# A change to a kernel

A Trainium2 kernel in raw Bass. Each change is traced through the code before it is run; then its result is given, and at the end why.

## The inputs

The reference program's inputs, by name, type and shape:

~~~text
L0_attn_hidden_states: float32 [1, 1024, 512]
L0_attn_wq: float32 [512, 512]
L0_attn_bq: float32 [512]
L0_attn_wk: float32 [512, 512]
L0_attn_bk: float32 [512]
L0_attn_wv: float32 [512, 512]
L0_attn_bv: float32 [512]
L0_attn_wl: float32 [512, 512]
L0_attn_bl: float32 [512]
L0_ffn_k0: bool [512, 512]
L0_ffn_s0: float32 []
L0_ffn_k1: bool [512, 512]
L0_ffn_s1: float32 []
L0_ffn_k2: bool [512, 512]
L0_ffn_s2: float32 []
L1_attn_Wq: float32 [512, 512]
L1_attn_Wk: float32 [512, 512]
L1_attn_Wv: float32 [512, 512]
L1_attn_Wo: float32 [512, 512]
L1_ffn_gate_w: float32 [16, 512]
L1_ffn_w_gate_up: float32 [16, 256, 512]
L1_ffn_w_down: float32 [16, 512, 128]
L1_ffn_shared_w_gate_up: float32 [1024, 512]
L1_ffn_shared_w_down: float32 [512, 512]
~~~

## The kernel

This version passes the check below. Parts that the changes do not touch are left out, as marked.

~~~python
from contextlib import ExitStack
import concourse.bass as bass
from concourse import mybir
F32 = mybir.dt.float32
# ... lines 5 to 10 stand in the diff
P = 128
D = 512
DC = D // P
T = 1024 // P
G = 4
H = 32
HD = D // H
# ... lines 18 to 24 stand in the diff
BIG = 1e30
# ... lines 26 to 52 stand in the diff
        def sem(name):
            return ctx.enter_context(nc.semaphore(name))
        banks = [ctx.enter_context(nc.psum_tensor(f"bank{i}", [P, 512], F32)) for i in range(8)]
        X = sb("X", [P, T, D], F32)
        W = sb("W", [P, 8, DC * D], F32R)
        XR = sb("XR", [P, 2 * DC * G * P], F32R)
        XT = XR[:, :].rearrange("p (a c n) -> p a c n", a=2, c=DC)
        RP = sb("RP", [P, 8192], F32R)
        FP = sb("FP", [P, 18432], F32)
        ident = sb("ident", [P, P], F32)
# ... lines 63 to 65 left out
        factor = sb("factor", [P, 2, DC], F32)
# ... lines 67 to 69 left out
        epst = sb("epst", [P, 1], F32)
        st6 = sb("st6", [P, T, 6], F32)
        mv = sb("mv", [P, T, 2], F32)
        std = sb("std", [P, T], F32)
# ... lines 74 to 79 stand in the diff
        qkrow = FP[:, 0:4096].rearrange("p (h t r) -> p h t r", h=H, t=G)
        vrow = FP[:, 4096:6144].rearrange("p (d t h) -> p d t h", d=HD, t=G)
        cx = FP[:, 4096:6144].rearrange("p (s d) -> p s d", d=HD)
        qT = FP[:, 6144:10240].rearrange("p (s h) -> p s h", h=H)
# ... lines 84 to 100 left out
        PT = FP[:, 10752:12800].rearrange("p (b w h q) -> p b w h q", b=2, w=2, h=G)
        cT = FP[:, 12800:13824]
        co = FP[:, 13824:14336]
        XT2 = XR[:, 0:2048].rearrange("p (b a c n) -> p b a c n", b=2, a=2, c=DC)
# ... lines 105 to 124 stand in the diff
        S = Ring(banks[6:8], sem("sbank_full"), sem("sbank_free"))
        x_in = [sem(f"x_in{g}") for g in range(2)]
# ... lines 127 to 133 stand in the diff
        out_done = sem("out_done")
        w_high = sem("w_high")
        w_split = sem("w_split")
# ... lines 137 to 146 left out
        stats_ready = sem("stats_ready")
# ... lines 148 to 160 left out
        ctx_ready = sem("ctx_ready")
        we_high = sem("we_high")
        we_split = sem("we_split")
# ... lines 164 to 170 stand in the diff
        def wsplit(n):
            return (W[:, 2 * n, :].rearrange("p (c n) -> p c n", c=DC), W[:, 2 * n + 1, :].rearrange("p (c n) -> p c n", c=DC))
        def window(i):
            cur, prev = i % 3, (i - 1) % 3
            if i == 0:
                return cur, 0
# ... lines 177 to 186 stand in the diff
            xin = x.rearrange("(g t p) n -> g p t n", g=2, p=P)
            sp.dma_start(X[:, 0:G, :], xin[0]).then_inc(x_in[0], 16)
            for n, w in enumerate((wq, wk, wv)):
                sp.dma_start(raw_a[n].rearrange("p (c n) -> p c n", c=DC), w.rearrange("(c p) n -> p c n", p=P)).then_inc(wa_in[n], 16)
            sp.dma_start(biasf, bias.rearrange("(a b) n -> a b n", a=1)).then_inc(bias_in, 16)
            sp.dma_start(rope[:, :, :, :], rope_c.rearrange("(t p) a d -> p t a d", p=P)).then_inc(consts_in, 16)
            sp.dma_start(factor[:, :, :], factor_c).then_inc(consts_in, 16)
            for n, s in enumerate((s0, s1, s2)):
                sp.dma_start(scales[:, n:n + 1], s.broadcast_to([P, 1])).then_inc(consts_in, 16)
            sp.dma_start(X[:, G:T, :], xin[1]).then_inc(x_in[1], 16)
            for n, k in enumerate((k0, k1, k2)):
# ... lines 198 to 227 stand in the diff
            sp.wait_ge(out_done, 16 * T)
        @block.tensor
        def _(pe):
            def product(bank, terms):
                for n, (lhs, rhs) in enumerate(terms):
                    mm = nc.tensor.matmul(bank, lhs, rhs, start=(n == 0), stop=(n == len(terms) - 1))
                return mm
            def split_terms(lhs, rhs):
                return [t for lh, ll, rh, rl in zip(*lhs, *rhs) for t in ((lh, rh), (lh, rl), (ll, rh))]
            def transpose_row(name, src):
                b = V.fill(pe, name)
                for c in range(DC):
                    mm = nc.tensor.transpose(b[:, c * P:(c + 1) * P], src[:, c * P:(c + 1) * P], ident[:, :])
                mm.then_inc(V.full, 1)
            def tokens(j):
                return [[XT[:, a, c, j * P:(j + 1) * P] for c in range(DC)] for a in range(2)]
# ... lines 244 to 248 left out
            for g in range(2):
# ... lines 250 to 260 left out
                def to_heads(ring, n, src, count):
                    A.drained(pe, ("rows", g, n, G - 1))
                    for a in range(count // 4):
                        b = ring.fill(pe, ("heads", g, n, a))
                        for m in range(4):
                            mm = nc.tensor.transpose(b[:, m * P:(m + 1) * P], src[:, 4 * a + m, :, :], ident[:, :])
# ... lines 267 to 324 left out
            def stack(name, src):
                for a in range(4):
                    b = A.fill(pe, name + (a,))
                    for m in range(4):
                        pr = 2 * (4 * a + m)
                        mm = nc.tensor.transpose(b[:, m * P:(m + 1) * P], src[:, pr:pr + 2, :], ident[:, :])
                    mm.then_inc(A.full, 1)
# ... lines 332 to 356 left out
            def key_scores(i, hg):
                r = half(hg % 2)
                for w in range(1 if i == 0 else 2):
                    b = S.fill(pe, ("keyscores", i, hg, w))
                    for m in range(4):
                        pr = 4 * (hg // 2) + m
                        mm = nc.tensor.matmul(b[:, m * P:(m + 1) * P], kS[r, pr, (i - w) % 3, :], qM[r, pr, :],
                                              start=True, stop=True)
                    mm.then_inc(S.full, 1)
            def weigh(i, hg):
# ... lines 367 to 370 left out
                for m in range(4):
                    h = 8 * (hg // 2) + 2 * m + hg % 2
                    for w in range(nw):
                        mm = nc.tensor.matmul(C.banks[h // 16][32 * (h % 4):32 * (h % 4) + 32, (h // 4 % 4) * P:(h // 4 % 4 + 1) * P],
# ... lines 375 to 383 left out
            for i in range(T):
# ... lines 385 to 397 left out
                for a in range(2):
                    pe.wait_ge(ctx_ready, 2 * i + a + 1)
                    b = V.fill(pe, ("context2", i, a))
                    for m in range(4):
                        mm = nc.tensor.transpose(b[:, m * P:(m + 1) * P], cT[:, (4 * a + m) * P:(4 * a + m + 1) * P], ident[:, :])
                    mm.then_inc(V.full, 1)
                V.drained(pe, ("context2", i, 1))
                transpose_row(("co", i), co)
                V.drained(pe, ("co", i))
                pe.wait_ge(w_split, 7)
# ... lines 408 to 457 stand in the diff
            def own(ins):
                ins.then_inc(dve, 1)
                steps[0] += 1
                v.wait_ge(dve, steps[0])
            def tt(o, a, b, op):
                return nc.vector.tensor_tensor(o, a, b, op)
            def tile_parts(j):
                return [XT[:, a, :, j * P:(j + 1) * P] for a in range(2)]
            def split_xt(name, parts):
                b = V.take(v, name)[:, :].rearrange("p (c n) -> p c n", c=DC)
                hi, lo = parts
                own(nc.vector.tensor_copy(hi, b))
                tt(lo, b, hi.bitcast(F32), ALU.subtract).then_inc(V.free, 1)
# ... lines 471 to 592 left out
            def front(i):
# ... lines 594 to 598 left out
                tt(ksp[:, :, HD:2 * HD], kf.rearrange("p (h d) -> p h d", d=HD), ksp[:, :, 0:HD], ALU.subtract).then_inc(ksp_ready, 1)
# ... lines 600 to 604 left out
            def row_maxima(i):
                n = P if i == 0 else 2 * P
                for f in range(H // 2):
                    b = V.take(v, ("rowscores", i, f))[:, :].rearrange("p (a k) -> p a k", a=2)[:, :, 0:n]
                    h = 4 * (f // 2) + f % 2
                    nc.vector.tensor_reduce(hmax[:, h:h + 3:2], b, AX, ALU.max).then_inc(V.free, 1)
                V.drained(v, ("rowscores", i, H // 2 - 1))
                m = hmax[:, :].rearrange("p (h a) -> p h a", a=1)
# ... lines 613 to 624 stand in the diff
                for a in range(2):
                    b = V.take(v, ("context2", i, a))[:, :].rearrange("p (h r) -> p h r", r=32)
                    s = hsum[:, a, :].rearrange("p (h r) -> p h r", r=1)
                    own(nc.vector.reciprocal(s, b[:, :, HD:HD + 1]))
                    tt(co[:, a * 256:(a + 1) * 256].rearrange("p (h d) -> p h d", d=HD), b[:, :, 0:HD], s.broadcast_to([P, 16, HD]),
                       ALU.mult).then_inc(V.free, 1)
                split_xt(("co", i), [XT2[:, 1, a] for a in range(2)])
                b = V.take(v, ("wo", i))
                tt(X[:, i, :], X[:, i, :], b[:, :], ALU.add).then_inc(V.free, 1)
                V.drained(v, ("wo", i))
                ins = stats(i)
                if i < T - 1:
                    ins.then_inc(dve, 1)
# ... lines 638 to 700 stand in the diff
                        steps[0] += 1
                ins.then_inc(stats_ready, 1)
                normalise(slice(g * G, g * G + G), 5 + g)
        @block.scalar
        def _(s):
            steps = [0]
            def act(o, i, func, **kw):
                return nc.scalar.activation(o, i, func, **kw)
            def high_part(n, slot, raw, arrived):
                s.wait_ge(arrived, 16)
                act(W[:, 2 * slot, :], raw, ACT.Copy).then_inc(w_high, 1)
            def roots(tiles, batch):
                s.wait_ge(stats_ready, batch + 1)
                act(std[:, tiles], mv[:, tiles, 1], ACT.Sqrt, bias=epst[:, 0:1]).then_inc(std_ready, 1)
# ... lines 715 to 741 left out
            for g in range(2):
# ... lines 743 to 745 left out
                for layer, dst in ((0, h1), (1, h2)):
                    for o in range(DC):
# ... lines 748 to 752 left out
                        act(hf[:, o % 2, :], b[:, :], ACT.Relu, scale=scales[:, layer:layer + 1]).then_inc(A.free, 1)
                roots(slice(g * G, g * G + G), 2 + g)
            high_part(6, 3, raw_c[3], wc_in[3])
            def front(i):
# ... lines 757 to 765 left out
                act(vaug[:, i % 3, :, 0:HD], b[:, :].rearrange("p (h d) -> p h d", d=HD), ACT.Copy).then_inc(A.free, 1)
                for a in range(4):
                    b = A.take(s, ("kstack", i, a))
                    act(kS[:, 4 * a:4 * a + 4, i % 3, :], b[:, :].rearrange("p (m k) -> p m k", m=4), ACT.Copy).then_inc(A.free, 1)
# ... lines 770 to 776 stand in the diff
                    front(i + 1)
                for a in range(4):
                    b = A.take(s, ("qmstack", i, a))
                    act(qM[:, 4 * a:4 * a + 4, :], b[:, :].rearrange("p (m k) -> p m k", m=4), ACT.Copy).then_inc(A.free, 1)
                for hg in range(8):
                    n = 8 * i + hg
                    if n >= 2:
                        s.wait_ge(weighed, n - 1)
# ... lines 785 to 808 stand in the diff
            nc.gpsimd.memset(ident[:, :], 0.0).then_inc(ident_ready, 1)
            p.wait_ge(ident_ready, 1)
# ... lines 811 to 816 stand in the diff
            nc.gpsimd.affine_select(out=identb[:, :], in_=identb[:, :], compare_op=ALU.not_equal, fill=1.0, base=0,
                                    pattern=[[-1, P]], channel_multiplier=1).then_inc(masks_ready, 1)
            for k, (base, step) in enumerate(((0, -1), (-1, 1), (0, -1))):
# ... lines 820 to 825 stand in the diff
            nc.gpsimd.memset(ksp[:, :, 3 * HD + 2:KS], 0.0).then_inc(pads_ready, 1)
            nc.gpsimd.memset(vaug[:, :, :, HD + 1:32], 0.0).then_inc(pool, 1)
            nc.gpsimd.memset(vaug[:, :, :, HD:HD + 1], 1.0).then_inc(pads_ready, 1)
            for i in range(T):
                for hg in range(8):
                    nw = 1 if i == 0 else 2
                    for w in range(nw):
                        S.drained(p, ("keyscores", i, hg, w))
                        pt = PT[:, hg % 2, w]
                        if w == 0:
                            ins = nc.gpsimd.affine_select(out=pt, in_=pt, compare_op=ALU.is_ge, fill=0.0, base=0,
                                                          pattern=[[0, 4], [1, P]], channel_multiplier=-1)
                        else:
# ... lines 839 to 861 stand in the diff
    import numpy as np
# ... lines 863 to 868 stand in the diff
        "wq": a["L0_attn_wq"].T, "wk": a["L0_attn_wk"].T, "wv": a["L0_attn_wv"].T,
        "bias": np.stack([a["L0_attn_bq"], a["L0_attn_bk"], a["L0_attn_bv"]]),
        "k0": a["L0_ffn_k0"], "k1": a["L0_ffn_k1"], "k2": a["L0_ffn_k2"],
# ... lines 872 to 879 stand in the diff
    for name, array in [*lay.items(), *_constants(np).items()]:
        array = np.ascontiguousarray(array)
# ... lines 882 to 887 stand in the diff
~~~

## The check

Each version is built for the chip and then run in the instruction-level simulator with its race detector on. The run must end, and the outputs must be finite and agree with the reference within bounds. A version can fail by a data race, a semaphore race, a deadlock, NaN or inf, wrong values, a read of memory that it has not written, or a refusal by the build. The simulator fills memory that was never written with NaN and refuses most reads of bytes that still belong to an earlier tile.

## Change 1, to the kernel above

~~~diff
--- before.py
+++ after.py
@@ -5,6 +5,8 @@
 F32R = mybir.dt.float32r
 BF16 = mybir.dt.bfloat16
 U8 = mybir.dt.uint8
+U32 = mybir.dt.uint32
+I32 = mybir.dt.int32
 ALU = mybir.AluOpType
 ACT = mybir.ActivationFunctionType
 AX = mybir.AxisListType.X
@@ -18,7 +20,10 @@
 KS = 64
 E = 16
 SE = 4
-NE = SE + E
+TOP = 2
+NB = T * TOP + E - 1
+WB, XB_, YB_ = 4, 3, 3
+YG = 12
 EPS = 1e-5
 SCALE = HD ** -0.5
 CONSTS = 5 * 16
@@ -26,27 +31,34 @@
 CH = 16
 NCH = P // CH
 WCOLS = DC * 2 * P + D
+TABLE = E + E * E + T + NB
+ITEMS = ([("shared", 0, e) for e in range(SE)] + [("block", b) for b in range(12)] + [("shared", 1, 0)]
+         + [("block", b) for b in range(12, 22)] + [("shared", 1, 1)] + [("block", b) for b in range(22, NB)]
+         + [("shared", 1, e) for e in range(2, SE)])
 class Ring:
     def __init__(self, banks, full, free):
         self.banks, self.full, self.free = banks, full, free
         self.number, self.taken = {}, 0
     def fill(self, pe, name):
-        n = len(self.number)
+        n, size = len(self.number), len(self.banks)
         assert name not in self.number
         self.number[name] = n
-        if n >= 2:
-            pe.wait_ge(self.free, n - 1)
-        return self.banks[n % 2]
+        if n >= size:
+            pe.wait_ge(self.free, n - size + 1)
+        return self.banks[n % size]
+    def filled(self, engine, name):
+        n = self.number[name]
+        engine.wait_ge(self.full, n + 1)
+        return self.banks[n % len(self.banks)]
     def take(self, engine, name):
         n = self.number[name]
         assert n == self.taken, (name, n, self.taken)
         self.taken += 1
-        engine.wait_ge(self.full, n + 1)
-        return self.banks[n % 2]
+        return self.filled(engine, name)
     def drained(self, engine, name):
         engine.wait_ge(self.free, self.number[name] + 1)
-def build(nc, x, wq, wk, wv, bias, k0, k1, k2, s0, s1, s2, aq, ak, av, ao, gate, wgu, wd, sgu, sd,
-          rope_c, factor_c, select_c, rank_c, out):
+def build(nc, x, wq, wk, wv, bias, k0, k1, k2, s0, s1, s2, aq, ak, av, ao, gate, experts, shared,
+          rope_c, factor_c, table_c, out, xs, ys):
     with ExitStack() as ctx:
         def sb(name, shape, dt):
             return ctx.enter_context(nc.sbuf_tensor(name, shape, dt))
@@ -74,6 +86,12 @@
         rstd = sb("rstd", [P, T], F32)
         small = sb("small", [P, 4, CH], F32)
         hmax = sb("hmax", [P, H], F32)
+        before = sb("before", [P, P], BF16)
+        onesb = sb("onesb", [P, P], BF16)
+        picked = sb("picked", [P, T + 1, E], BF16)
+        slots = sb("slots", [P, TOP, T], U32)
+        owner = sb("owner", [1, NB + 1], I32)
+        share = sb("share", [P, TOP, T], F32)
         hsum = sb("hsum", [P, 2, G * G], F32)
         biasf = FP[0:1, 16384:17920].rearrange("p (n d) -> p n d", n=3)
         biasr = RP[0:1, 0:3072].rearrange("p (a n d) -> p a n d", a=2, n=3)
@@ -105,20 +123,32 @@
         qS = XR[:, 2048:4096].rearrange("p (a q) -> p a q", q=P)
         qM = RP[:, 0:2048].rearrange("p (a q) -> p a q", q=P)
         kS = RP[:, 2048:8192].rearrange("p (a s k) -> p a s k", s=3, k=P)
-        raw_e = [FP[:, b * WCOLS:(b + 1) * WCOLS] for b in range(3)]
-        selr = FP[0:2 * E, 4608:4608 + E * P]
-        sg = FP[:, 6656:7680].rearrange("p (b n) -> p b n", b=2)
-        ac = FP[:, 7680:8192]
-        gates = FP[:, 9216:9216 + DC * E]
-        lg, l2, ex, oh1, oh2, tmp, cw = (FP[:, 9344 + 64 * n:9344 + 64 * (n + 1)].rearrange("p (t e) -> p t e", e=E)
-                                         for n in range(7))
-        cst = FP[:, 9856:9984].rearrange("p (t a e) -> p t a e", t=G, a=2)
-        rank = FP[:, 10048:10048 + E]
-        tiny = FP[:, 10112:10176].rearrange("p (a t) -> p a t", t=G)
-        ah = RP[:, 0:2048].rearrange("p (b a n) -> p b a n", b=2, a=2)
-        cTr = RP[0:2 * E, 2048:2560]
-        selx = RP[0:2 * E, 2560:2560 + E * P].rearrange("p (e n) -> p e n", e=E)
-        gr = RP[:, 4608:4608 + 2 * DC * E].rearrange("p (a c e) -> p a c e", a=2, c=DC)
+        wblock = [FP[:, c:c + WCOLS] for c in (14336, 14336 + WCOLS, 0, WCOLS)]
+        xblock = FP[:, 3072:4608].rearrange("p (b n) -> p b n", b=XB_)
+        xbT = FP[:, 4608:5632].rearrange("p (b c n) -> p b c n", b=2, c=DC)
+        yblock = FP[:, 5632:7168].rearrange("p (b n) -> p b n", b=YB_)
+        sg = FP[:, 7168:8192].rearrange("p (b n) -> p b n", b=2)
+        gathered = FP[:, 8192:14336].rearrange("p (b n) -> p b n", b=YG)
+        ac = FP[:, 17408:17920]
+        ab = FP[:, 17920:18176].rearrange("p (b n) -> p b n", b=2)
+        gates = FP[:, 17408:17472]
+        table = FP[:, 17920:17920 + TABLE]
+        rank, first, full, block_no = (table[:, a:b] for a, b in ((0, E), (E, E + E * E), (E + E * E, E + E * E + T),
+                                                                 (E + E * E + T, TABLE)))
+        lg, l2, tmp = (FP[:, 8192 + 128 * n:8320 + 128 * n].rearrange("p (t e) -> p t e", e=E) for n in range(3))
+        oh, oslot = (FP[:, a:a + 256].rearrange("p (k t e) -> p k t e", k=TOP, e=E) for a in (8576, 8832))
+        ranks = FP[:, 9088:9088 + (T + 1) * E].rearrange("p (t e) -> p t e", e=E)
+        nblocks, base, ends = (FP[:, 9232 + E * n:9232 + E * (n + 1)] for n in range(3))
+        over = FP[:, 9280:9408].rearrange("p (e k) -> p e k", k=T)
+        firsts = FP[:, 9408:9664].rearrange("p (e f) -> p e f", f=E)
+        passed = FP[0:1, 9664:9664 + NB * E].rearrange("p (b e) -> p b e", e=E)
+        ownf = FP[0:1, 10176:10176 + NB]
+        slotf = FP[:, 10240:10256].rearrange("p (k t) -> p k t", k=TOP)
+        tiny = FP[:, 10256:10296].rearrange("p (a t) -> p a t", t=T)
+        XT3 = [XT, RP[:, 0:4096].rearrange("p (a c n) -> p a c n", a=2, c=DC)]
+        ah = RP[:, 4096:6144].rearrange("p (b a n) -> p b a n", b=2, a=2)
+        gr = RP[:, 6144:6144 + 2 * DC * E].rearrange("p (a c e) -> p a c e", a=2, c=DC)
+        zeros = RP[:, 6144:8192].bitcast(F32)
         V = Ring(banks[0:2], sem("vbank_full"), sem("vbank_free"))
         A = Ring(banks[2:4], sem("abank_full"), sem("abank_free"))
         C = Ring(banks[4:6], sem("cbank_full"), sem("cbank_free"))
@@ -127,7 +157,21 @@
         wa_in = [sem(f"wa_in{n}") for n in range(3)]
         k_in = [sem(f"k_in{n}") for n in range(3)]
         wc_in = [sem(f"wc_in{n}") for n in range(4)]
-        we_in = [sem(f"we_in{n}") for n in range(3)]
+        shared_in = [sem(f"shared_in{n}") for n in range(2)]
+        wblock_in = [sem(f"wblock_in{n}") for n in range(WB)]
+        xblock_in = [sem(f"xblock_in{n}") for n in range(XB_)]
+        yblock_out = [sem(f"yblock_out{n}") for n in range(YB_)]
+        tile_gathered = [sem(f"tile_gathered{t}") for t in range(T)]
+        zeros_ready = sem("zeros_ready")
+        zeroed = sem("zeroed")
+        picked_ready = sem("picked_ready")
+        slots_ready = sem("slots_ready")
+        owner_ready = sem("owner_ready")
+        scattered = sem("scattered")
+        silu_done = sem("silu_done")
+        combined = sem("combined")
+        XBank = Ring(banks[0:1], sem("xtbank_full"), sem("xtbank_free"))
+        YBank = Ring(banks[1:2], sem("ybank_full"), sem("ybank_free"))
         consts_in = sem("consts_in")
         bias_in = sem("bias_in")
         gate_in = sem("gate_in")
@@ -164,7 +208,6 @@
         gate_ready = sem("gate_ready")
         logits_shifted = sem("logits_shifted")
         logits_exp = sem("logits_exp")
-        cst_ready = sem("cst_ready")
         act_ready = sem("act_ready")
         down_done = sem("down_done")
         acc_done = sem("acc_done")
@@ -177,10 +220,12 @@
             if prev < cur:
                 return slice(prev, cur + 1, cur - prev), P
             return slice(cur, prev + 1, prev - cur), 0
-        def expert(n):
-            k = 2 * (n % 3)
-            return [(W[:, k + a, 0:DC * 2 * P].rearrange("p (c g n) -> p c g n", c=DC, g=2),
-                     W[:, k + a, DC * 2 * P:WCOLS]) for a in range(2)]
+        def halves(e):
+            return [(W[:, 2 * e + a, 0:DC * 2 * P].rearrange("p (c g n) -> p c g n", c=DC, g=2),
+                     W[:, 2 * e + a, DC * 2 * P:WCOLS]) for a in range(2)]
+        def last_fill(k):
+            return ("up", k, 1 if ITEMS[k][0] == "shared" else 0)
+        item_of = {item[1]: k for k, item in enumerate(ITEMS) if item[0] == "block"}
         block = ctx.enter_context(nc.Block())
         @block.sync
         def _(sp):
@@ -198,30 +243,44 @@
                 if n >= 1:
                     sp.wait_ge(k_ready, 1 + (n - 1) * DC)
                 sp.dma_start(kraw[:, :, :], k.rearrange("(c p) n -> p c n", p=P)).then_inc(k_in[n], 16)
+            sp.wait_ge(zeros_ready, 1)
+            for b in range(0, NB, 4):
+                n = min(4, NB - b)
+                sp.dma_start(xs[b * P:(b + n) * P, :].rearrange("(b p) n -> p b n", p=P),
+                             zeros.rearrange("p (b n) -> p b n", b=4)[:, 0:n, :]).then_inc(zeroed, 16)
             sp.wait_ge(x_ready, T)
             for n, w in enumerate((aq, ak, av, ao)):
                 sp.dma_start(raw_c[n].rearrange("p (c n) -> p c n", c=DC), w.rearrange("(c p) n -> p c n", p=P)).then_inc(wc_in[n], 16)
-            sp.wait_ge(stats_ready, 5)
-            sp.dma_start(gates.rearrange("p (c e) -> p c e", c=DC), gate.rearrange("(c p) e -> p c e", p=P)).then_inc(gate_in, 16)
-            sp.dma_start(selr, select_c).then_inc(gate_in, 16)
-            sp.dma_start(rank, rank_c).then_inc(gate_in, 16)
-            for n in range(2 * NE):
-                e = n % NE
-                b = n % 3
-                if n >= 3:
-                    sp.wait_ge(we_split, n - 2)
-                gu = raw_e[b][:, 0:DC * 2 * P].rearrange("p (c a n) -> p c a n", c=DC, a=2)
-                dn = raw_e[b][:, DC * 2 * P:WCOLS]
-                if e < SE:
-                    src = sgu.rearrange("(c p) (a s n) -> p c a s n", p=P, a=2, s=SE)[:, :, :, e, :]
-                    for a in range(2):
-                        sp.dma_start(gu[:, :, a, :], src[:, :, a, :]).then_inc(we_in[b], 16)
-                    sp.dma_start(dn, sd[e * P:(e + 1) * P, :]).then_inc(we_in[b], 16)
-                else:
-                    src = wgu[e - SE].rearrange("(c p) (a n) -> p c a n", p=P, a=2)
-                    for a in range(2):
-                        sp.dma_start(gu[:, :, a, :], src[:, :, a, :]).then_inc(we_in[b], 16)
-                    sp.dma_start(dn, wd[e - SE]).then_inc(we_in[b], 16)
+            sp.wait_ge(w_split, 7)
+            for e in range(SE):
+                if e >= 2:
+                    sp.wait_ge(we_split, e - 1)
+                sp.dma_start(wblock[e % 2], shared[e]).then_inc(shared_in[e % 2], 16)
+                if e == 1:
+                    sp.dma_start(gates.rearrange("p (c e) -> p c e", c=DC), gate.rearrange("(c p) e -> p c e", p=P)).then_inc(gate_in, 16)
+                    sp.dma_start(table, table_c).then_inc(gate_in, 16)
+            def load_weights(b):
+                if b < 2:
+                    sp.wait_ge(we_split, b + 3)
+                if b >= WB:
+                    sp.wait_ge(down_done, item_of[b - WB] + 1)
+                e = nc.sync.value_load(owner[0:1, b:b + 1], min_val=0, max_val=E - 1)
+                sp.dma_start(wblock[b % WB], experts[bass.ds(e, 1), :, :].rearrange("a p n -> (a p) n")).then_inc(wblock_in[b % WB], 16)
+            def load_tokens(b):
+                if b >= XB_:
+                    sp.wait_ge(XBank.full, b - XB_ + 1)
+                sp.dma_start(xblock[:, b % XB_, :], xs[b * P:(b + 1) * P, :]).then_inc(xblock_in[b % XB_], 16)
+            sp.wait_ge(owner_ready, 1)
+            for b in range(WB - 1):
+                load_weights(b)
+            sp.wait_ge(scattered, 16 * TOP * T)
+            load_tokens(0)
+            load_tokens(1)
+            for b in range(NB):
+                if b + 2 < NB:
+                    load_tokens(b + 2)
+                if b + 3 < NB:
+                    load_weights(b + 3)
             for t in range(T):
                 sp.wait_ge(x_ready, 3 * T + t + 1)
                 sp.dma_start(out[t * P:(t + 1) * P, :], X[:, t, :]).then_inc(out_done, 16)
@@ -408,50 +467,78 @@
                 b = V.fill(pe, ("wo", i))
                 product(b[:, :], split_terms(tokens2(1), chunks(wsplit(3)))).then_inc(V.full, 1)
             acc = banks[4:8]
-            def up(n, part, ring, name):
-                b = ring.fill(pe, name)
-                w = [[m[:, c, part, :] for c in range(DC)] for m, _ in expert(n)]
-                product(b[:, :], split_terms(w, [[XT[:, a, c, :] for c in range(DC)] for a in range(2)])).then_inc(ring.full, 1)
-            def down(n):
-                e = n % NE
-                pe.wait_ge(act_ready, n + 1)
-                (_, dh), (_, dl) = expert(n)
-                hi, lo = (ah[:, n % 2, a, :] for a in range(2))
-                for j in range(G):
-                    for k, (l, r) in enumerate(((hi, dh), (hi, dl), (lo, dh))):
-                        mm = nc.tensor.matmul(acc[j][:, :], l[:, j * P:(j + 1) * P], r,
-                                              start=(e == 0 and k == 0), stop=(e == NE - 1 and k == 2))
-                mm.then_inc(down_done, 1)
             for g in range(2):
                 for j in range(G):
                     pe.wait_ge(x_ready, 2 * T + g * G + j + 1)
                     transpose_row(("x3", g * G + j), X[:, g * G + j, :])
-                V.drained(pe, ("x3", g * G + G - 1))
-                pe.wait_ge(gate_ready, 3)
-                b = V.fill(pe, ("logits", g))
-                for j in range(G):
-                    mm = product(b[:, j * E:(j + 1) * E], split_terms(tokens(j), [[gr[:, a, c, :] for c in range(DC)] for a in range(2)]))
-                mm.then_inc(V.full, 1)
-                for e in range(NE):
-                    n = g * NE + e
-                    if e == SE:
-                        pe.wait_ge(cst_ready, g + 1)
-                        b = V.fill(pe, ("combine", g))
-                        for j in range(G):
-                            mm = nc.tensor.transpose(b[0:2 * E, j * P:(j + 1) * P], cst[:, j, :, :], ident[:, :])
-                        mm.then_inc(V.full, 1)
-                    pe.wait_ge(we_split, n + 1)
-                    up(n, 0, A, ("gate", n))
-                    up(n, 1, V, ("up", n))
-                    if e >= SE:
-                        V.drained(pe, ("combine", g))
-                        b = V.fill(pe, ("share", n))
-                        nc.tensor.matmul(b[:, :], selx[:, e - SE, :], cTr, start=True, stop=True).then_inc(V.full, 1)
-                    if e >= 1:
-                        if e == 1 and g == 1:
-                            pe.wait_ge(acc_done, G)
-                        down(n - 1)
-                down(n)
+            pe.wait_ge(gate_ready, 2)
+            V.drained(pe, ("x3", T - 1))
+            b = V.fill(pe, "logits")
+            for t in range(T):
+                x3 = [[XT3[t // G][:, a, c, t % G * P:(t % G + 1) * P] for c in range(DC)] for a in range(2)]
+                mm = product(b[:, t * E:(t + 1) * E], split_terms(x3, [[gr[:, a, c, :] for c in range(DC)] for a in range(2)]))
+            mm.then_inc(V.full, 1)
+            def turn(b):
+                pe.wait_ge(xblock_in[b % XB_], 16 * (b // XB_ + 1))
+                if b == 0:
+                    V.drained(pe, "ranks")
+                bank = XBank.fill(pe, ("xblock", b))
+                for c in range(DC):
+                    mm = nc.tensor.transpose(bank[:, c * P:(c + 1) * P], xblock[:, b % XB_, c * P:(c + 1) * P], ident[:, :])
+                mm.then_inc(XBank.full, 1)
+            def up(k):
+                if ITEMS[k][0] == "shared":
+                    _, g, e = ITEMS[k]
+                    if g == 0:
+                        pe.wait_ge(we_split, e + 1)
+                    x3 = [[XT3[g][:, a, c, :] for c in range(DC)] for a in range(2)]
+                    for part in range(2):
+                        bank = A.fill(pe, ("up", k, part))
+                        w = [[m[:, c, part, :] for c in range(DC)] for m, _ in halves(e)]
+                        product(bank[:, :], split_terms(w, x3)).then_inc(A.full, 1)
+                else:
+                    b = ITEMS[k][1]
+                    pe.wait_ge(wblock_in[b % WB], 16 * (b // WB + 1))
+                    XBank.drained(pe, ("xblock", b))
+                    bank = A.fill(pe, ("up", k, 0))
+                    w = wblock[b % WB][:, 0:DC * 2 * P].rearrange("p (c g n) -> p c g n", c=DC, g=2)
+                    for part in range(2):
+                        mm = product(bank[:, part * P:(part + 1) * P], [(w[:, c, part, :], xbT[:, b % 2, c, :]) for c in range(DC)])
+                    mm.then_inc(A.full, 1)
+            def down(k):
+                if ITEMS[k][0] == "shared":
+                    _, g, e = ITEMS[k]
+                    pe.wait_ge(act_ready, g * SE + e + 1)
+                    if g == 1 and e == 0:
+                        pe.wait_ge(acc_done, G)
+                    (_, dh), (_, dl) = halves(e)
+                    hi, lo = (ah[:, k % 2, a, :] for a in range(2))
+                    for j in range(G):
+                        for n, (l, r) in enumerate(((hi, dh), (hi, dl), (lo, dh))):
+                            mm = nc.tensor.matmul(acc[j][:, :], l[:, j * P:(j + 1) * P], r,
+                                                  start=(e == 0 and n == 0), stop=(e == SE - 1 and n == 2))
+                    mm.then_inc(down_done, 1)
+                else:
+                    b = ITEMS[k][1]
+                    A.drained(pe, ("up", k, 0))
+                    bank = YBank.fill(pe, ("yblock", b))
+                    product(bank[:, :], [(ab[:, k % 2, :], wblock[b % WB][:, DC * 2 * P:WCOLS])]).then_inc(down_done, 1)
+            for k in range(len(ITEMS)):
+                if k + 1 < len(ITEMS) and ITEMS[k + 1][0] == "block":
+                    turn(ITEMS[k + 1][1])
+                up(k)
+                if k == 0:
+                    pe.wait_ge(picked_ready, 2)
+                    b = V.fill(pe, "ranks")[:, 0:(T + 1) * E]
+                    nc.tensor.matmul(b, before[:, :], picked[:, :, :], start=True, stop=False)
+                    for t in range(T):
+                        nc.tensor.matmul(b[:, (t + 1) * E:(T + 1) * E], onesb[:, :], picked[:, t:t + 1, :].broadcast_to([P, T - t, E]),
+                                         start=False, stop=False)
+                    nc.tensor.matmul(b, onesb[:, :], picked[:, T:T + 1, :].broadcast_to([P, T + 1, E]), start=False, stop=True)\
+                        .then_inc(V.full, 1)
+                if k >= 1:
+                    down(k - 1)
+            down(len(ITEMS) - 1)
         @block.vector
         def _(v):
             steps = [0]
@@ -613,12 +700,18 @@
                 q = qsp[:, i % 2]
                 own(nc.vector.tensor_copy(q[:, :, 3 * HD:3 * HD + 1].bitcast(F32R), m))
                 tt(q[:, :, 3 * HD + 1:3 * HD + 2], m, q[:, :, 3 * HD:3 * HD + 1], ALU.subtract).then_inc(max_ready, 1)
+            def shared_low(e):
+                v.wait_ge(we_high, e + 1)
+                tt(W[:, 2 * e + 1, 0:WCOLS], wblock[e % 2], W[:, 2 * e, 0:WCOLS].bitcast(F32), ALU.subtract).then_inc(we_split, 1)
             front(0)
             row_maxima(0)
             for i in range(T):
                 if i + 1 < T:
                     front(i + 1)
                     row_maxima(i + 1)
+                else:
+                    for e in range(SE - 1):
+                        shared_low(e)
                 v.wait_ge(weighed, 8 * (i + 1))
                 for a in range(2):
                     nc.vector.tensor_copy(cT[:, a * 512:(a + 1) * 512], C.banks[a][:, :]).then_inc(ctx_ready, 1)
@@ -638,63 +731,103 @@
                     steps[0] += 1
             ins.then_inc(stats_ready, 1)
             normalise(slice(0, T), 4)
-            v.wait_ge(gate_in, 48)
+            v.wait_ge(gate_in, 32)
             gv = gates.rearrange("p (c e) -> p c e", c=DC)
             nc.vector.tensor_copy(gr[:, 0], gv).then_inc(gate_ready, 1)
             v.wait_ge(gate_ready, 1)
             tt(gr[:, 1], gv, gr[:, 0].bitcast(F32), ALU.subtract).then_inc(gate_ready, 1)
-            nc.vector.tensor_copy(RP[0:2 * E, 2560:2560 + E * P], selr).then_inc(gate_ready, 1)
-            for g in range(2):
-                for j in range(G):
-                    split_xt(("x3", g * G + j), tile_parts(j))
-                rk = rank.rearrange("p (a e) -> p a e", a=1).broadcast_to([P, G, E])
-                b = V.take(v, ("logits", g))
-                nc.vector.tensor_copy(lg, b[:, 0:G * E].rearrange("p (t e) -> p t e", e=E)).then_inc(V.free, 1)
-                V.drained(v, ("logits", g))
-                def best(src, one, mx):
-                    m = tiny[:, mx, :].rearrange("p (t a) -> p t a", a=1)
-                    r = tiny[:, 2, :].rearrange("p (t a) -> p t a", a=1)
-                    own(nc.vector.tensor_reduce(tiny[:, mx, :], src, AX, ALU.max))
-                    own(tt(tmp, src, m.broadcast_to([P, G, E]), ALU.is_equal))
-                    own(tt(tmp, tmp, rk, ALU.mult))
-                    own(nc.vector.tensor_reduce(tiny[:, 2, :], tmp, AX, ALU.max))
-                    own(tt(one, tmp, r.broadcast_to([P, G, E]), ALU.is_equal))
-                best(lg, oh1, 0)
-                tt(ex, lg, tiny[:, 0, :].rearrange("p (t a) -> p t a", a=1).broadcast_to([P, G, E]), ALU.subtract).then_inc(logits_shifted, 1)
-                own(nc.vector.scalar_tensor_tensor(l2, oh1, -BIG, lg, ALU.mult, ALU.add))
-                best(l2, oh2, 1)
-                own(tt(oh1, oh1, oh2, ALU.add))
-                v.wait_ge(logits_exp, g + 1)
-                own(tt(cw, ex, oh1, ALU.mult))
-                own(nc.vector.tensor_reduce(tiny[:, 2, :], cw, AX, ALU.add))
-                own(nc.vector.reciprocal(tiny[:, 3, :], tiny[:, 2, :]))
-                own(tt(cw, cw, tiny[:, 3, :].rearrange("p (t a) -> p t a", a=1).broadcast_to([P, G, E]), ALU.mult))
-                own(nc.vector.tensor_copy(cst[:, :, 0, :].bitcast(F32R), cw))
-                tt(cst[:, :, 1, :], cw, cst[:, :, 0, :], ALU.subtract).then_inc(cst_ready, 1)
-                for e in range(NE):
-                    n = g * NE + e
-                    if e == SE:
-                        b = V.take(v, ("combine", g))
-                        nc.vector.tensor_copy(cTr, b[0:2 * E, :]).then_inc(V.free, 1)
-                    b = V.take(v, ("up", n))
-                    A.drained(v, ("gate", n))
-                    if n >= 1:
-                        v.wait_ge(act_ready, n)
-                    tt(ac, sg[:, n % 2, :], b[:, :], ALU.mult).then_inc(V.free, 1)
-                    V.drained(v, ("up", n))
-                    if e >= SE:
-                        b = V.take(v, ("share", n))
-                        tt(ac, ac, b[:, :], ALU.mult).then_inc(V.free, 1)
-                        V.drained(v, ("share", n))
-                    if n >= 2:
-                        v.wait_ge(down_done, n - 1)
-                    own(nc.vector.tensor_copy(ah[:, n % 2, 0, :], ac))
-                    tt(ah[:, n % 2, 1, :], ac, ah[:, n % 2, 0, :].bitcast(F32), ALU.subtract).then_inc(act_ready, 1)
-                v.wait_ge(down_done, (g + 1) * NE)
+            nc.vector.memset(picked[:, T, :], 0.0).then_inc(picked_ready, 1)
+            for t in range(T):
+                split_xt(("x3", t), [XT3[t // G][:, a, :, t % G * P:(t % G + 1) * P] for a in range(2)])
+            def spread(vec, axis, shape):
+                form = "p (a n) -> p a n" if axis == 1 else "p (n a) -> p n a"
+                return vec.rearrange(form, a=1).broadcast_to(shape)
+            b = V.take(v, "logits")
+            nc.vector.tensor_copy(lg, b[:, 0:T * E].rearrange("p (t e) -> p t e", e=E)).then_inc(V.free, 1)
+            V.drained(v, "logits")
+            def best(src, one, mx):
+                own(nc.vector.tensor_reduce(tiny[:, mx, :], src, AX, ALU.max))
+                own(tt(tmp, src, spread(tiny[:, mx, :], 2, [P, T, E]), ALU.is_equal))
+                own(tt(tmp, tmp, spread(rank, 1, [P, T, E]), ALU.mult))
+                own(nc.vector.tensor_reduce(tiny[:, 2, :], tmp, AX, ALU.max))
+                own(tt(one, tmp, spread(tiny[:, 2, :], 2, [P, T, E]), ALU.is_equal))
+            best(lg, oh[:, 0], 0)
+            own(nc.vector.scalar_tensor_tensor(l2, oh[:, 0], -BIG, lg, ALU.mult, ALU.add))
+            best(l2, oh[:, 1], 1)
+            tt(picked[:, 0:T, :], oh[:, 0], oh[:, 1], ALU.add).then_inc(picked_ready, 1)
+            tt(tiny[:, 3, :], tiny[:, 1, :], tiny[:, 0, :], ALU.subtract).then_inc(logits_shifted, 1)
+            def place():
+                b = V.take(v, "ranks")
+                nc.vector.tensor_copy(ranks, b[:, 0:(T + 1) * E].rearrange("p (t e) -> p t e", e=E)).then_inc(V.free, 1)
+                V.drained(v, "ranks")
+                own(tt(over, spread(ranks[:, T, :], 2, [P, E, T]), spread(full, 1, [P, E, T]), ALU.is_gt))
+                own(nc.vector.tensor_reduce(nblocks, over, AX, ALU.add))
+                own(tt(firsts, first.rearrange("p (e f) -> p e f", f=E), spread(nblocks, 1, [P, E, E]), ALU.mult))
+                own(nc.vector.tensor_reduce(base, firsts, AX, ALU.add))
+                own(nc.vector.scalar_tensor_tensor(ranks[:, 0:T, :], spread(base, 1, [P, T, E]), float(P), ranks[:, 0:T, :], ALU.mult, ALU.add))
+                for k in range(TOP):
+                    own(tt(oslot[:, k], oh[:, k], ranks[:, 0:T, :], ALU.mult))
+                own(nc.vector.tensor_reduce(slotf, oslot, AX, ALU.add))
+                nc.vector.tensor_copy(slots[:, :, :], slotf).then_inc(slots_ready, 1)
+                own(tt(ends, base, nblocks, ALU.add))
+                own(tt(passed, spread(ends[0:1, :], 1, [1, NB, E]), spread(block_no[0:1, :], 2, [1, NB, E]), ALU.is_le))
+                own(nc.vector.tensor_reduce(ownf, passed, AX, ALU.add))
+                nc.vector.tensor_scalar(owner[0:1, 0:NB], ownf, float(E - 1), None, ALU.min).then_inc(owner_ready, 1)
+                v.wait_ge(logits_exp, 1)
+                own(nc.vector.tensor_scalar(tiny[:, 4, :], tiny[:, 3, :], 1.0, None, ALU.add))
+                own(nc.vector.reciprocal(share[:, 0, :], tiny[:, 4, :]))
+                own(tt(share[:, 1, :], tiny[:, 3, :], share[:, 0, :], ALU.mult))
+            def collect(g):
                 for j in range(G):
                     t = g * G + j
                     tt(X[:, t, :], X[:, t, :], banks[4 + j][:, :], ALU.add).then_inc(acc_done, 1)
-                    v.wait_ge(acc_done, t + 1)
+            def combine(t):
+                v.wait_ge(tile_gathered[t], 16 * TOP)
+                for k in range(TOP):
+                    nc.vector.scalar_tensor_tensor(X[:, t, :], gathered[:, (TOP * t + k) % YG, :], share[:, k, t:t + 1], X[:, t, :],
+                                                   ALU.mult, ALU.add).then_inc(combined, 1)
+                    v.wait_ge(combined, TOP * t + k + 1)
+            nshared = 0
+            for k, item in enumerate(ITEMS):
+                if item == ("shared", 0, SE - 1):
+                    shared_low(SE - 1)
+                if k + 1 < len(ITEMS) and ITEMS[k + 1][0] == "block":
+                    b = ITEMS[k + 1][1]
+                    bank = XBank.take(v, ("xblock", b))[:, :].rearrange("p (c n) -> p c n", c=DC)
+                    if b >= 2:
+                        v.wait_ge(down_done, item_of[b - 2] + 1)
+                    nc.vector.tensor_copy(xbT[:, b % 2], bank).then_inc(XBank.free, 1)
+                v.wait_ge(silu_done, k + 1)
+                if item[0] == "shared":
+                    bank = A.filled(v, ("up", k, 1))
+                    if nshared >= 1:
+                        v.wait_ge(act_ready, nshared)
+                    nshared += 1
+                    tt(ac, sg[:, k % 2, :], bank[:, :], ALU.mult).then_inc(A.free, 2)
+                    A.drained(v, ("up", k, 1))
+                    if k >= 2:
+                        v.wait_ge(down_done, k - 1)
+                    own(nc.vector.tensor_copy(ah[:, k % 2, 0, :], ac))
+                    tt(ah[:, k % 2, 1, :], ac, ah[:, k % 2, 0, :].bitcast(F32), ALU.subtract).then_inc(act_ready, 1)
+                else:
+                    bank = A.filled(v, ("up", k, 0))
+                    v.wait_ge(down_done, k - 1)
+                    tt(ab[:, k % 2, :], sg[:, k % 2, 0:P], bank[:, P:2 * P], ALU.mult).then_inc(A.free, 1)
+                if k == 0:
+                    place()
+                if item == ("block", 3):
+                    v.wait_ge(scattered, 16 * TOP * T)
+                    v.wait_ge(down_done, SE)
+                    collect(0)
+            for g in range(2):
+                for j in range(G):
+                    combine(g * G + j)
+                if g == 1:
+                    v.wait_ge(down_done, len(ITEMS))
+                    collect(1)
+                    v.wait_ge(acc_done, T)
+                for j in range(G):
+                    t = g * G + j
                     ins = stats(t)
                     if j < G - 1:
                         ins.then_inc(dve, 1)
@@ -770,7 +903,11 @@
                 for a in range(4):
                     b = A.take(s, ("qstack", i, a))
                     act(qS[:, 4 * a:4 * a + 4, :], b[:, :].rearrange("p (m k) -> p m k", m=4), ACT.Copy).then_inc(A.free, 1)
+            def shared_high(e):
+                s.wait_ge(shared_in[e % 2], 16 * (e // 2 + 1))
+                act(W[:, 2 * e, 0:WCOLS], wblock[e % 2], ACT.Copy).then_inc(we_high, 1)
             s.wait_ge(pads_ready, 5)
+            s.wait_ge(zeroed, 16 * ((NB + 3) // 4))
             front(0)
             for i in range(T):
                 if i + 1 < T:
@@ -785,24 +922,26 @@
                     for w in range(1 if i == 0 else 2):
                         b = S.take(s, ("keyscores", i, hg, w))
                         act(PT[:, hg % 2, w], b[:, :].rearrange("p (m q) -> p m q", m=4), ACT.Exp, scale=SCALE).then_inc(S.free, 1)
+                    if i == T - 1 and hg % 2 == 1 and hg // 2 < SE - 1:
+                        shared_high(hg // 2)
             roots(slice(0, T), 4)
-            def expert_high(n):
-                s.wait_ge(we_in[n % 3], 48 * (n // 3 + 1))
-                if n >= 3:
-                    s.wait_ge(down_done, n - 2)
-                act(W[:, 2 * (n % 3), 0:WCOLS], raw_e[n % 3], ACT.Copy).then_inc(we_high, 1)
-            expert_high(0)
+            V.drained(s, ("wo", T - 1))
+            shared_high(SE - 1)
+            s.wait_ge(logits_shifted, 1)
+            act(tiny[:, 3, :], tiny[:, 3, :], ACT.Exp).then_inc(logits_exp, 1)
+            for k, item in enumerate(ITEMS):
+                bank = A.filled(s, ("up", k, 0))
+                n = D if item[0] == "shared" else P
+                if k >= 2:
+                    A.drained(s, last_fill(k - 2))
+                act(sg[:, k % 2, 0:n], bank[:, 0:n], ACT.Silu).then_inc(silu_done, 1)
+                if k >= 1 and ITEMS[k - 1][0] == "block":
+                    b = ITEMS[k - 1][1]
+                    s.wait_ge(down_done, k)
+                    if b >= YB_:
+                        s.wait_ge(yblock_out[b % YB_], 16 * (b // YB_))
+                    act(yblock[:, b % YB_, :], YBank.banks[0][:, :], ACT.Copy).then_inc(YBank.free, 1)
             for g in range(2):
-                s.wait_ge(logits_shifted, g + 1)
-                act(ex, ex, ACT.Exp).then_inc(logits_exp, 1)
-                for e in range(NE):
-                    n = g * NE + e
-                    if n + 1 < 2 * NE:
-                        expert_high(n + 1)
-                    b = A.take(s, ("gate", n))
-                    if n >= 2:
-                        s.wait_ge(act_ready, n - 1)
-                    act(sg[:, n % 2, :], b[:, :], ACT.Silu).then_inc(A.free, 1)
                 roots(slice(g * G, g * G + G), 5 + g)
         @block.gpsimd
         def _(p):
@@ -811,6 +950,7 @@
             nc.gpsimd.affine_select(out=ident[:, :], in_=ident[:, :], compare_op=ALU.not_equal, fill=1.0, base=0,
                                     pattern=[[-1, P]], channel_multiplier=1).then_inc(ident_ready, 1)
             nc.gpsimd.memset(qkrow[:, :, :, HD:2 * HD], 0.0).then_inc(pads_ready, 1)
+            nc.gpsimd.memset(zeros, 0.0).then_inc(zeros_ready, 1)
             nc.gpsimd.memset(maskb[:, :], 0.0).then_inc(masks_ready, 1)
             nc.gpsimd.memset(identb[:, :], 0.0).then_inc(masks_ready, 1)
             p.wait_ge(masks_ready, 2)
@@ -820,6 +960,10 @@
                 m = maskb[:, k * P:(k + 1) * P]
                 nc.gpsimd.affine_select(out=m, in_=m, compare_op=ALU.is_ge, fill=-BIG, base=base,
                                         pattern=[[step, P]], channel_multiplier=-step).then_inc(masks_ready, 1)
+            nc.gpsimd.memset(onesb[:, :], 1.0).then_inc(pool, 1)
+            p.wait_ge(pool, 1)
+            nc.gpsimd.affine_select(out=before[:, :], in_=onesb[:, :], compare_op=ALU.is_ge, fill=0.0, base=-1,
+                                    pattern=[[1, P]], channel_multiplier=-1).then_inc(pool, 1)
             p.wait_ge(w_split, 6)
             nc.gpsimd.memset(qsp[:, :, :, 3 * HD:KS], 0.0).then_inc(pads_ready, 1)
             nc.gpsimd.memset(ksp[:, :, 3 * HD:3 * HD + 2], -1.0).then_inc(pads_ready, 1)
@@ -839,23 +983,33 @@
                             ins = nc.gpsimd.affine_select(out=pt, in_=pt, compare_op=ALU.is_ge, fill=0.0, base=-1,
                                                           pattern=[[0, 4], [-1, P]], channel_multiplier=1)
                         ins.then_inc(pt_masked if w == nw - 1 else pool, 1)
-            for n in range(2 * NE):
-                p.wait_ge(we_high, n + 1)
-                k = 2 * (n % 3)
-                nc.gpsimd.tensor_tensor(W[:, k + 1, 0:WCOLS], raw_e[n % 3], W[:, k, 0:WCOLS].bitcast(F32), ALU.subtract)\
-                    .then_inc(we_split, 1)
+            p.wait_ge(zeroed, 16 * ((NB + 3) // 4))
+            p.wait_ge(slots_ready, 1)
+            for t in range(T):
+                for k in range(TOP):
+                    nc.gpsimd.indirect_dma_start(xs, bass.IndirectOffsetOnAxis(slots[:, k, t:t + 1], 0), X[:, t, :], None).then_inc(scattered, 16)
+            for b in range(NB):
+                YBank.drained(p, ("yblock", b))
+                nc.gpsimd.dma_start(ys[b * P:(b + 1) * P, :], yblock[:, b % YB_, :]).then_inc(yblock_out[b % YB_], 16)
+            for r in range(YB_):
+                p.wait_ge(yblock_out[r], 16 * len(range(r, NB, YB_)))
+            for t in range(T):
+                if TOP * t + TOP > YG:
+                    p.wait_ge(combined, TOP * t + TOP - YG)
+                for k in range(TOP):
+                    nc.gpsimd.indirect_dma_start(gathered[:, (TOP * t + k) % YG, :], None, ys,
+                                                 bass.IndirectOffsetOnAxis(slots[:, k, t:t + 1], 0)).then_inc(tile_gathered[t], 16)
 def _constants(np):
     inv = (1.0 / np.power(np.float32(10000.0), np.arange(0, HD, 2, dtype=np.float32) / np.float32(HD))).astype(np.float32)
     freqs = np.arange(T * P, dtype=np.float32)[:, None] * inv[None, :]
     cos, sin = np.cos(freqs), np.sin(freqs)
     f = np.where(np.arange(D) < round(D * 0.8), 2.0, 2.0 * -0.8 / (1.0 - 0.8)).astype(np.float32).reshape(DC, P).T
-    select = np.zeros((2 * E, E, P))
-    for e in range(E):
-        select[e, e] = select[E + e, e] = 1.0
+    e = np.arange(E)
+    table = np.concatenate([E - e, (e[None, :] < e[:, None]).reshape(-1), P * np.arange(T), np.arange(NB)])
     tables = {
         "rope": np.stack([np.concatenate([cos, cos], 1), np.concatenate([-sin, sin], 1)], 1),
-        "factor": np.stack([2 * f, f], 1), "select": select.reshape(2 * E, E * P),
-        "rank": np.broadcast_to(np.arange(E, 0, -1), (P, E)),
+        "factor": np.stack([2 * f, f], 1),
+        "table": np.broadcast_to(table, (P, TABLE)),
     }
     return {k: np.ascontiguousarray(t, dtype=np.float32) for k, t in tables.items()}
 def kernel(**inputs):
@@ -863,6 +1017,10 @@
     import concourse.bacc as _bacc
     from concourse import mybir as _mybir
     from concourse.bass_utils import run_bass_kernel_spmd as _run
+    def by_partition(gate_up, down):
+        n = gate_up.shape[0]
+        gu = gate_up.reshape(n, 2, P, DC, P).transpose(0, 4, 3, 1, 2).reshape(n, P, DC * 2 * P)
+        return np.concatenate([gu, down.transpose(0, 2, 1)], axis=2)
     a = {k: np.asarray(v) for k, v in inputs.items()}
     lay = {
         "x": a["L0_attn_hidden_states"][0],
@@ -872,8 +1030,9 @@
         "s0": a["L0_ffn_s0"].reshape(1, 1), "s1": a["L0_ffn_s1"].reshape(1, 1), "s2": a["L0_ffn_s2"].reshape(1, 1),
         "aq": a["L1_attn_Wq"].T, "ak": a["L1_attn_Wk"].T, "av": a["L1_attn_Wv"].T, "ao": a["L1_attn_Wo"].T,
         "gate": a["L1_ffn_gate_w"].T,
-        "wgu": a["L1_ffn_w_gate_up"].transpose(0, 2, 1), "wd": a["L1_ffn_w_down"].transpose(0, 2, 1),
-        "sgu": a["L1_ffn_shared_w_gate_up"].T, "sd": a["L1_ffn_shared_w_down"].T,
+        "experts": by_partition(a["L1_ffn_w_gate_up"].reshape(E, 2, P, D), a["L1_ffn_w_down"]),
+        "shared": by_partition(a["L1_ffn_shared_w_gate_up"].reshape(2, SE, P, D).transpose(1, 0, 2, 3),
+                               a["L1_ffn_shared_w_down"].reshape(D, SE, P).transpose(1, 0, 2)),
     }
     nc = _bacc.Bacc("TRN2", target_bir_lowering=False, num_devices=1)
     arrays, args = {}, []
@@ -882,6 +1041,8 @@
         arrays[f"in_{name}_dram"] = array
         args.append(nc.dram_tensor(f"in_{name}_dram", array.shape, _mybir.dt.from_np(array.dtype), kind="ExternalInput").ap())
     args.append(nc.dram_tensor("out_0_dram", (T * P, D), _mybir.dt.from_np(np.dtype("float32")), kind="ExternalOutput").ap())
+    for name in ("slots_in", "slots_out"):
+        args.append(nc.dram_tensor(name, (NB * P, D), _mybir.dt.from_np(np.dtype("float32")), kind="Internal").ap())
     build(nc, *args)
     r = _run(nc, [arrays], core_ids=[0])
     return r.results[0]["out_0_dram"].reshape(1, T * P, D)
~~~

### Trace

1. The diff, hunk by hunk.
- Constants: NB = 8*2+15 = 31, TABLE = 16+256+8+31 = 311, ITEMS = 4+12+1+10+1+9+2 = 39 entries.
- Ring: ring size taken from `len(self.banks)`, plus `filled`.
- SBUF: `before`, `onesb`, `picked`, `slots`, `owner`, `share`; new FP/RP views.
- Semaphores: per-slot DMA semaphores; XBank on bank 0, YBank on bank 1.
- sync: zero fill of `xs`, shared loads, `value_load` weights, token loads.
- PE: logits in one bank, `turn`, `up`, `down`, ranks matmuls.
- vector: routing, `place`, `collect`, `combine`.
- scalar: `shared_high`, Silu loop, yblock copies.
- gpsimd: zeros, `before`, scatter, `ys` stores, gather.
- host: `by_partition`, table, two internal DRAM tensors.

2. Do the FP views collide? wblock covers 14336-15872, 15872-17408, 0-1536, 1536-3072; xblock ends at 4608, xbT 5632, yblock 7168, sg 8192, gathered 14336. Routing scratch runs 8192 to 10296: ranks 9088-9232, nblocks/base/ends to 9280, over to 9408, firsts to 9664, passed 9664-10160, ownf 10176-10207, slotf 10240, tiny 10256. `ac` shares 17408 with `gates`, which vector reads before its first `ac`. `ab` shares 17920 with `table`; the last table read is in `place()` at k=0, and the first `ab` is at k=4, both on vector. Disjoint or ordered.

3. SBUF: the new tensors add about 1.1 KiB. The five big ones are 204800 bytes against about 212992. The small left-out tensors prevent an exact total; the visible small ones are a few KiB.

4. `zeros` is RP 6144-8192. Who else uses it? kS covers it; the first layer-1 kS write is in ACT `front(0)`, behind `s.wait_ge(zeroed, 16 * ((NB + 3) // 4))` = 128, matching 8 DMAs. The last DMA has n = 3. Layer-0 `h1`/`h2` are defined in left-out lines; if either lies there, the fill would conflict. That cannot be decided here.

5. Shared weights. Sync waits w_split 7, loads e=0,1, then e=2 after we_split 1 and e=3 after 2. ACT runs `shared_high(0..2)` at hg 1,3,5 of i=7; vector runs `shared_low(0..2)` before waiting weighed 64. Is this a cycle? ACT at hg=5 needs shared_in[0] = 32, hence we_split 1, hence vector after we_high 1, given at hg=1. No cycle. Slots 0,2,4 of W were last read by PE in front(7), before the keyscores ACT has consumed. Slots 6,7 wait on `V.drained(s, ("wo", T - 1))`. The e=2 increment of shared_in[0] follows the e=0 wait through we_high and we_split.

6. Ranks. `before` keeps i-p-1 >= 0, so the matmul counts earlier partitions. The ones matmul for tile t adds to columns t+1..8; for t=7 only the total column. One start covers all 144 columns, one zero block closes. Pool wrote `before` with only `pool`; PE later waits pt_masked from a later Pool instruction, and the Trainium skill's GPSIMD page says a core starts the next instruction after its own share, so that all-core completion covers both. `picked_ready` reaches 2 through memset and add. Values are 0/1 in bf16 and sum in fp32: exact.

7. Slots. nblocks counts 128k < total; the sum is at most floor((2048+16*127)/128) = 31 = NB. Base is the prefix over f<e; slot = 128*base+rank. Unused blocks clamp owner to 15 and yield zero rows. Every `ys` row is written before a gather, by blocks 0..30.

8. Start-up cycle? Sync does load_weights(0), (1), needing we_split 3 and 4, before load_tokens(0). PE's `turn(0)` in iteration k=3 needs those tokens. Vector at k=3 does `shared_low(SE - 1)` before `XBank.take`, and ACT has done shared_high(3) before its loop. we_split 4 arrives and tokens follow. `V.drained(pe, "ranks")` frees banks 0/1.

9. Middle trip, k=5 (block 1). Vector wants to copy block 2 into xbT[0] and waits down_done item_of[0]+1 = 5. PE: turn(2), up(5), then down(4). up(5) needs XBank.drained block 1, given by vector at k=4; down(4) needs A.drained up 4, also given. ACT silu(5) waits last_fill(3). down_done 5 comes, so vector proceeds. Across shared item 16: block 12 waits item 14+1 = 15, already due. Closed.

10. A ring: shared items fill two banks and vector increments free by 2 after silu_done; block items free 1. ACT reads the bank and vector reads it only after `v.wait_ge(silu_done, k + 1)`, so no two engines meet in a bank. sg[k%2] waits the k-2 drain; ah/ab wait down_done k-1, meaning items 0..k-2 done. Shared sums use banks 4-7 and complete groups in XBank/YBank do not touch their bits.

11. Loads: load_tokens(b+2) waits XBank.full b; load_weights(b+3) waits down_done for block b-1. At b=4: PE reaches down(block 3) after turn(block 5), whose load was issued at sync trip 3. No cycle. Each slot semaphore is reused only after its previous data was consumed.

12. YBank: one bank; ACT at iteration k copies item k-1 after down_done k. PE's next down fill waits that free. yblock slot b waits yblock_out 16*(b//3). Last item 38 is shared, so block 30 (item 36) is copied at k=37. Final waits are 11,10,10 stores times 16.

13. DRAM: scatter waits the zero fill; rows are unique, as the Trainium skill's DMA page demands for one indirect DMA. Sync and vector wait 256 = 16 scatters. collect(0) changes X only afterwards. Gather t=6 reuses gathered slots 0,1 after combined 2; t=7 after 4.

14. collect(0) to combine(0) on X is a vector read after write with no acc_done wait at that point. Later `own` steps in shared items wait on vector instructions issued afterwards; the ScalarE/VectorE queues are strict FIFO per the Trainium skill, and combine is many instructions away. collect(1) waits down_done 39, then acc_done 8 before stats. Closed.

15. Legality and layout: the block matmuls use fp32 wblock, xbT and ab from SBUF, 128 or 512 columns into one bank; indirect DMA is on gpsimd. `by_partition` yields (n, p, c, part, f), matching "(c g n)"; the shared reshape gives SE slices. The argument order matches `build`. Routing share is 1/(1+exp(l2-l1)) and its complement, equal to the removed normalised form.

16. No fault is certain. The riskiest new access is the xs scatter followed by token loads, closed by `sp.wait_ge(scattered, 16 * TOP * T)`. Residual risk: the left-out tenants of RP 6144-8192 and of FP above 14336, and how the detector treats overlapping indirect writes. The forecast is a pass.

Verdict before the run: it passes the check (chance of passing: 70 in 100).

### Result

The version passed the check.

## Why change 1 passed

A near version deadlocked:

~~~text
DeadlockException: Deadlock detected!
simulate(): machine quiescent with 53 timeline(s) still parked — deadlock:
  core 0 I-10046: parked on SemWait { wait: SyncWait { sync_type: semaphore, id: 102, ant_name: Some("abank_full"), wait_mode: sem_ge_imm, wait_value: Some(163), wait_reg: None }, receive_overhead_ns: 8 }
  core 0 I-10528: parked on SemWait { wait: SyncWait { sync_type: semaphore, id: 143, ant_name: Some("slots_ready"), wait_mode: sem_ge_imm, wait_value: Some(1), wait_reg: None }, receive_overhead_ns: 8 }
[cut]
~~~

From that version to this one:

~~~diff
--- before.py
+++ after.py
@@ -133,5 +133,5 @@
         ab = FP[:, 17920:18176].rearrange("p (b n) -> p b n", b=2)
         gates = FP[:, 17408:17472]
-        table = FP[:, 17472:17472 + TABLE]
+        table = FP[:, 17920:17920 + TABLE]
         rank, first, full, block_no = (table[:, a:b] for a, b in ((0, E), (E, E + E * E), (E + E * E, E + E * E + T),
                                                                  (E + E * E + T, TABLE)))
@@ -528,5 +528,5 @@
                     turn(ITEMS[k + 1][1])
                 up(k)
-                if k == 1:
+                if k == 0:
                     pe.wait_ge(picked_ready, 2)
                     b = V.fill(pe, "ranks")[:, 0:(T + 1) * E]
@@ -757,24 +757,25 @@
             tt(picked[:, 0:T, :], oh[:, 0], oh[:, 1], ALU.add).then_inc(picked_ready, 1)
             tt(tiny[:, 3, :], tiny[:, 1, :], tiny[:, 0, :], ALU.subtract).then_inc(logits_shifted, 1)
-            b = V.take(v, "ranks")
-            nc.vector.tensor_copy(ranks, b[:, 0:(T + 1) * E].rearrange("p (t e) -> p t e", e=E)).then_inc(V.free, 1)
-            V.drained(v, "ranks")
-            own(tt(over, spread(ranks[:, T, :], 2, [P, E, T]), spread(full, 1, [P, E, T]), ALU.is_gt))
-            own(nc.vector.tensor_reduce(nblocks, over, AX, ALU.add))
-            own(tt(firsts, first.rearrange("p (e f) -> p e f", f=E), spread(nblocks, 1, [P, E, E]), ALU.mult))
-            own(nc.vector.tensor_reduce(base, firsts, AX, ALU.add))
-            own(nc.vector.scalar_tensor_tensor(ranks[:, 0:T, :], spread(base, 1, [P, T, E]), float(P), ranks[:, 0:T, :], ALU.mult, ALU.add))
-            for k in range(TOP):
-                own(tt(oslot[:, k], oh[:, k], ranks[:, 0:T, :], ALU.mult))
-            own(nc.vector.tensor_reduce(slotf, oslot, AX, ALU.add))
-            nc.vector.tensor_copy(slots[:, :, :], slotf).then_inc(slots_ready, 1)
-            own(tt(ends, base, nblocks, ALU.add))
-            own(tt(passed, spread(ends[0:1, :], 1, [1, NB, E]), spread(block_no[0:1, :], 2, [1, NB, E]), ALU.is_le))
-            own(nc.vector.tensor_reduce(ownf, passed, AX, ALU.add))
-            nc.vector.tensor_scalar(owner[0:1, 0:NB], ownf, float(E - 1), None, ALU.min).then_inc(owner_ready, 1)
-            v.wait_ge(logits_exp, 1)
-            own(nc.vector.tensor_scalar(tiny[:, 4, :], tiny[:, 3, :], 1.0, None, ALU.add))
-            own(nc.vector.reciprocal(share[:, 0, :], tiny[:, 4, :]))
-            own(tt(share[:, 1, :], tiny[:, 3, :], share[:, 0, :], ALU.mult))
+            def place():
+                b = V.take(v, "ranks")
+                nc.vector.tensor_copy(ranks, b[:, 0:(T + 1) * E].rearrange("p (t e) -> p t e", e=E)).then_inc(V.free, 1)
+                V.drained(v, "ranks")
+                own(tt(over, spread(ranks[:, T, :], 2, [P, E, T]), spread(full, 1, [P, E, T]), ALU.is_gt))
+                own(nc.vector.tensor_reduce(nblocks, over, AX, ALU.add))
+                own(tt(firsts, first.rearrange("p (e f) -> p e f", f=E), spread(nblocks, 1, [P, E, E]), ALU.mult))
+                own(nc.vector.tensor_reduce(base, firsts, AX, ALU.add))
+                own(nc.vector.scalar_tensor_tensor(ranks[:, 0:T, :], spread(base, 1, [P, T, E]), float(P), ranks[:, 0:T, :], ALU.mult, ALU.add))
+                for k in range(TOP):
+                    own(tt(oslot[:, k], oh[:, k], ranks[:, 0:T, :], ALU.mult))
+                own(nc.vector.tensor_reduce(slotf, oslot, AX, ALU.add))
+                nc.vector.tensor_copy(slots[:, :, :], slotf).then_inc(slots_ready, 1)
+                own(tt(ends, base, nblocks, ALU.add))
+                own(tt(passed, spread(ends[0:1, :], 1, [1, NB, E]), spread(block_no[0:1, :], 2, [1, NB, E]), ALU.is_le))
+                own(nc.vector.tensor_reduce(ownf, passed, AX, ALU.add))
+                nc.vector.tensor_scalar(owner[0:1, 0:NB], ownf, float(E - 1), None, ALU.min).then_inc(owner_ready, 1)
+                v.wait_ge(logits_exp, 1)
+                own(nc.vector.tensor_scalar(tiny[:, 4, :], tiny[:, 3, :], 1.0, None, ALU.add))
+                own(nc.vector.reciprocal(share[:, 0, :], tiny[:, 4, :]))
+                own(tt(share[:, 1, :], tiny[:, 3, :], share[:, 0, :], ALU.mult))
             def collect(g):
                 for j in range(G):
@@ -813,4 +814,6 @@
                     v.wait_ge(down_done, k - 1)
                     tt(ab[:, k % 2, :], sg[:, k % 2, 0:P], bank[:, P:2 * P], ALU.mult).then_inc(A.free, 1)
+                if k == 0:
+                    place()
                 if item == ("block", 3):
                     v.wait_ge(scattered, 16 * TOP * T)
~~~

The easiest place to break is the start of the item loop. Both banks of ring `A` are filled by `up(0)`. `up(1)` can fill only after vector runs `.then_inc(A.free, 2)` for item 0. `if k == 0:` makes PE issue the ranks matmuls straight after `up(0)`. `place()` then runs after vector has freed item 0.

The near version issued them at `if k == 1:`, behind `up(1)`, while vector took "ranks" before entering its item loop. PE needed a free bank from vector, and vector needed ranks from PE. The message fits: `slots_ready` waiting for 1 is the Pool wait before the scatter. The wait for `abank_full` 163 is likely ACT waiting for `up(1)`'s first bank. The cut message does not print PE's or vector's wait. By the code, the PE line alone breaks this cycle (not run).

Moving `place()` behind item 0 puts its table reads after item 0 writes `ac`, 17408 to 17920. The old table, 17472 to 17783, lay inside that range. At 17920 to 18231 it overlaps, of what the item loop writes, only `ab`, first written at k=4. The deciding rule, that a full ring needs its consumer's release, comes from the code.

On a chip. No chip run of this version is shown, and a pass in the simulator leaves that open.

The trace in hindsight. The forecast was right. Steps 8 to 12 close most ring orders, and their counts recompute, but none states that PE issues ranks before `up(1)` asks for a freed `A` bank, the order the near version got wrong. Step 2 does close the table against `ab`.

Step 14 leans on FIFO order; the Trainium skill's VectorE page says same-engine order alone does not make a read after write safe, while an intervening op or semaphore wait does. The `own` waits in later shared items are the firmer reason.

Step 6's `pt_masked` wait rests on left-out lines. Steps 3 and 4 left space and the tenants of RP 6144-8192 open; the pass settles the space, and in the simulator the tenants and the indirect writes.

To carry over. When a routing matmul is moved into a loop over a two-bank ring, check that its issue comes before the first fill that needs a release from the engine waiting for its result. If its consumer moves later too, recheck what overwrites the constants it reads.
